# A change to a kernel

A Trainium2 kernel in Tile for eight cores. Each change is traced through the code before it is run; then its result is given, and at the end why.

## The inputs

From the reference program:

~~~python
kernel_name = 'mk_audio_tower_d1_tok_audfeat512_r4_3d3e04'
~~~

The reference program's inputs, by name, type and shape, before any split over the cores:

~~~text
x: bfloat16 [32, 375, 128]
L0_tok_W: bfloat16 [128, 640]
L0_tok_b: bfloat16 [128]
L0_tok_gamma: bfloat16 [128]
L0_tok_beta: bfloat16 [128]
L0_attn_Wqkv: bfloat16 [128, 384]
L0_attn_bqkv: bfloat16 [384]
L0_attn_Wout: bfloat16 [128, 128]
L0_attn_bout: bfloat16 [128]
L0_attn_ln_gamma: bfloat16 [128]
L0_attn_ln_beta: bfloat16 [128]
L0_attn_decay_logits: bfloat16 [8]
L0_ffn_gate_w: bfloat16 [8, 128]
L0_ffn_w1: bfloat16 [8, 128, 128]
L0_ffn_b1: bfloat16 [8, 128]
L0_ffn_w2: bfloat16 [8, 128, 128]
L0_ffn_b2: bfloat16 [8, 128]
L0_ffn_sw1: bfloat16 [128, 128]
L0_ffn_sb1: bfloat16 [128]
L0_ffn_sw2: bfloat16 [128, 128]
L0_ffn_sb2: bfloat16 [128]
~~~

## The kernel

This version passes the check below. Parts that the changes do not touch are left out, as marked.

~~~python
import random
from concourse import mybir
import concourse.bass as bass
from concourse.libnrt import PhysicalAddress, get_dma_mask_from_physical, logical_to_physical_core_id
F32 = mybir.dt.float32
BF = mybir.dt.bfloat16
AF = mybir.ActivationFunctionType
OP = mybir.AluOpType
AX = mybir.AxisListType
ET = mybir.EngineType
NB = 4
T = 371
TP = 384
EPS = 1e-5
def input_shard_spec():
    return {"x": (("core_a", "core_b", "hbm"), None, None)}
class Graph:
    NBANK = 7
    TICK = 3413.0
    def __init__(self):
        self.ops = []
        self.writers = {}
        self.readers = {}
        self.psrefs = {}
        self.bank = {}
    def op(self, eng, dur, fn, r=(), w=(), ps=(), lat=0, bias=0, alt=(), cols=None, after=()):
        i = len(self.ops)
        deps = set(after)
        for s in tuple(r) + tuple(ps):
            deps.update(self.writers.get(s, ()))
        for s in tuple(w):
            deps.update(self.writers.get(s, ()))
            deps.update(self.readers.get(s, ()))
        for s in r:
            self.readers.setdefault(s, set()).add(i)
        for s in tuple(w) + (tuple(ps) if eng == "PE" else ()):
            self.writers.setdefault(s, set()).add(i)
        for s in ps:
            self.psrefs.setdefault(s, set()).add(i)
        ch = [(eng, dur, fn)] + list(alt)
        self.ops.append(dict(ch=ch, deps=sorted(deps), ps=tuple(ps), lat=lat, bias=bias, after=after,
                             cols=dur * 1.2 if cols is None else cols))
        return i
    @staticmethod
    def hop(a, b):
        if a == b:
            return 0 if a == "PE" else 130
        if a == "PE":
            return 200
        if b == "PE":
            return 175
        return 150
    def schedule(self, gain, win, seed=0, jitter=0.0):
        rng = random.Random(seed)
        n = len(self.ops)
        succ = [[] for _ in range(n)]
        for i, o in enumerate(self.ops):
            for d in o["deps"]:
                succ[d].append(i)
        cp = [0.0] * n
        for i in range(n - 1, -1, -1):
            o = self.ops[i]
            cp[i] = o["ch"][0][1] * (0.6 if o["ch"][0][0] == "PE" else 1.0) + max(
                [(o["lat"] or self.hop(o["ch"][0][0], self.ops[s]["ch"][0][0])) + cp[s] for s in succ[i]], default=0)
        pri = [cp[i] + gain * self.ops[i]["bias"] + rng.uniform(-jitter, jitter) for i in range(n)]
        left = [len(o["deps"]) for o in self.ops]
# ... lines 67 to 75 left out
        while ready:
# ... lines 77 to 123 left out
            free[eng] = end
            done[i] = (end, eng, o["lat"])
            for s in o["ps"]:
                psleft[s] -= 1
                if not psleft[s]:
                    banks[held.pop(s)] = end + (175 if eng != "PE" else 0)
            ready.discard(i)
            order.append((t, i, c, fill))
            for s in succ[i]:
                left[s] -= 1
                if not left[s]:
                    ready.add(s)
        assert len(order) == n
        return max(d[0] for d in done), order, bankof
    def emit(self, trials, filler):
        best = None
        for tr in trials:
            res = self.schedule(*tr)
            if best is None or res[0] < best[0]:
                best = res
        self.bank = best[2]
        for t, i, c, fill in best[1]:
            for _ in range(fill):
                filler()
            self.ops[i]["ch"][c][2]()
        return best[0]
def kernel(tc, ins, outs):
    nc = tc.nc
    out = outs[0]
    V, S, G, P = nc.vector, nc.scalar, nc.gpsimd, nc.tensor
    x = ins["x"]
    g = Graph()
    op = g.op
    with (
        tc.sbuf_pool(name="const", bufs=1) as cp,
        tc.psum_pool(name="ps", bufs=1) as pp,
        tc.tile_pool(name="dr", bufs=1, space=bass.MemoryType.DRAM) as dr,
    ):
        S.preload_act_table_set("natural_log_exp_and_others")
        banks = [pp.tile([128, 512], F32, name=f"bank{k}") for k in range(8)]
        fz = cp.tile([128, 256], BF, name="fz")
        def ps(sym, p, shape, dt=F32):
            ap = banks[g.bank[sym]][:]
            if dt is BF:
                ap = ap.bitcast(BF)
            n = 1
            for d in shape:
                n *= d
            ap = ap[0:p, 0:n]
            if len(shape) == 2:
                ap = ap.rearrange("p (a b) -> p a b", b=shape[1])
            elif len(shape) == 3:
                ap = ap.rearrange("p (a b c) -> p a b c", b=shape[1], c=shape[2])
            return ap
        def sb(name, shape, dt=BF):
            return cp.tile(shape, dt, name=name)
        def row(name):
            return ins[name][:].rearrange("(o c) -> o c", o=1)
        x_sb = sb("x_sb", [125, NB, 3, 128])
        wt_raw = sb("wt_raw", [128, 640])
        vecA = sb("vecA", [3, 128])
        vecs = sb("vecs", [32, 128])
        wqkv_raw = sb("wqkv_raw", [128, 384])
        wout_raw = sb("wout_raw", [128, 128])
        bvrow = sb("bvrow", [1, 128])
        gam3 = sb("gam3", [3, 128])
        dec_bc = sb("dec_bc", [128, 8])
        w1 = sb("w1", [128, 9, 128])
        w2 = sb("w2", [128, 9, 128])
        b2 = sb("b2", [9, 128])
        ident = sb("ident", [128, 128])
        ones_row = sb("ones_row", [1, 128])
        ocol = sb("ocol", [128, 1])
        mask01 = sb("mask01", [128, 128])
        cmat = sb("cmat", [128, 128])
        bmask = sb("bmask", [128, 8, 17])
        emask = sb("emask", [128, 2], F32)
        sel = sb("sel", [3, 3, 128])
        selg = sb("selg", [3, 3, 128])
        sel9 = sb("sel9", [9, 8, 128])
        tix = sb("tix", [128, 3, 8], F32)
        lbase = sb("lbase", [128, 8], F32)
        lnb = sb("lnb", [128, 8], F32)
        lt0 = sb("lt0", [128, 3, 8], F32)
        LT = sb("LT", [128, 3, 8], F32)
        epst = sb("epst", [128, 3, 8], F32)
        LTb = sb("LTb", [128, 3, 8, 16])
        WT = sb("WT", [128, 5, 128])
        colA = sb("colA", [128, 4], F32)
        cols = sb("cols", [128, 32], F32)
        colk = sb("colk", [128, 1], F32)
        r = sb("r", [128, NB, TP])
        bst = sb("bst", [128, NB, 6], F32)
        xT = sb("xT", [128, NB, 375])
        mv = sb("mv", [128, 2], F32)
        wq = sb("wq", [128, 384])
        rs_ = sb("rs_", [128, 1], F32)
        wz = sb("wz", [128, 128])
# ... lines 222 to 231 left out
        xi = []
        def dma(q, eng, o, i, r=(), w=(), lat=2200, bias=0):
            k = op(q, 400, lambda: eng.dma_start(out=o, in_=i), r=r, w=w, lat=lat, bias=bias,
                   after=() if bias or q != "SP" else tuple(xi))
            if bias and q == "SP":
                xi.append(k)
        with tc.collective(replica_groups=[list(range(8))], shared_outs=[allst[:], land[:]], sems=1 + NB) as cc:
            for b in range(0, NB, 2):
                dma("SP", nc.sync, x_sb[:, b:b + 2], xv[:, b:b + 2], w=[f"x{b}", f"x{b + 1}"], bias=99)
            dma("ACT", S, wt_raw[:], ins["L0_tok_W"][:, :], w=["wt"], lat=2500, bias=99)
            dma("ACT", S, vecA[0:1, :], row("L0_tok_b"), w=["vecA0"])
            dma("SP", nc.sync, vecA[1:2, :], row("L0_tok_gamma"), w=["vecA1"])
            dma("SP", nc.sync, vecA[2:3, :], row("L0_tok_beta"), w=["vecA2"])
            op("DVE", 80, lambda: V.memset(vecs[:], 0.0), w=["vecs"])
            VS = []
            def vload(a, b, src):
                VS.append(f"vecs{a}")
                dma("SP", nc.sync, vecs[a:b, :], src, r=["vecs"], w=[f"vecs{a}"])
            vload(3, 5, ins["L0_attn_bqkv"][0:256].rearrange("(o c) -> o c", o=2))
            vload(23, 24, row("L0_attn_ln_beta"))
            dma("SP", nc.sync, wqkv_raw[:], ins["L0_attn_Wqkv"][:, :], w=["wqkvr"])
            vload(22, 23, row("L0_attn_bout"))
            vload(14, 22, ins["L0_ffn_gate_w"][:, :])
            dma("SP", nc.sync, bvrow[:], ins["L0_attn_bqkv"][256:384].rearrange("(o c) -> o c", o=1), w=["bvrow"])
            dma("SP", nc.sync, wout_raw[:], ins["L0_attn_Wout"][:, :], w=["woutr"])
            vload(5, 6, row("L0_ffn_sb1"))
            vload(6, 14, ins["L0_ffn_b1"][:, :])
            dma("SP", nc.sync, w1[:, 0:8], ins["L0_ffn_w1"][:, :, :].rearrange("e h f -> h e f"), w=["w1"], lat=4000)
            dma("SP", nc.sync, w1[:, 8], ins["L0_ffn_sw1"][:, :], w=["w1s"])
            dma("SP", nc.sync, w2[:, 0:8], ins["L0_ffn_w2"][:, :, :].rearrange("e f h -> f e h"), w=["w2"], lat=4000)
            dma("SP", nc.sync, w2[:, 8], ins["L0_ffn_sw2"][:, :], w=["w2s"])
            dma("SP", nc.sync, b2[0:8, :], ins["L0_ffn_b2"][:, :], w=["b2"])
            dma("SP", nc.sync, b2[8:9, :], row("L0_ffn_sb2"), w=["b2s"])
            def mk_ident():
                G.memset(ident[:], 1.0)
                G.affine_select(out=ident[:], in_=ident[:], compare_op=OP.is_equal, fill=0.0, base=0,
                                pattern=[[1, 128]], channel_multiplier=-1)
            op("POOL", 400, mk_ident, w=["ident"])
            op("POOL", 600, lambda: G.dma_start(out=dec_bc[:], in_=ins["L0_attn_decay_logits"][:].partition_broadcast(128)),
               w=["dec"], lat=2500)
            op("POOL", 600, lambda: G.dma_start(out=gam3[:], in_=ins["L0_attn_ln_gamma"][:].partition_broadcast(3)),
               w=["gam3"], lat=2500)
            op("DVE", 80, lambda: V.memset(r[:, :, T:TP], 0.0), w=["rpad"])
            op("DVE", 150, lambda: V.memset(ones_row[:], 1.0), w=["ones_row"])
            op("DVE", 20, lambda: V.memset(ocol[:], 1.0 / 128), w=["ocol"])
            op("DVE", 20, lambda: V.memset(epsc[:], EPS), w=["epsc"])
            def mk_mask():
                G.memset(mask01[:], 1.0)
                G.affine_select(out=mask01[:], in_=mask01[:], compare_op=OP.is_ge, fill=0.0, base=0,
                                pattern=[[1, 128]], channel_multiplier=-1)
            op("POOL", 400, mk_mask, w=["mask01"])
            def mk_bmask():
                G.memset(bmask[:], 1.0)
                G.affine_select(out=bmask[:], in_=bmask[:], compare_op=OP.is_ge, fill=0.0, base=0,
                                pattern=[[-16, 8], [0, 17]], channel_multiplier=1)
                G.affine_select(out=bmask[:], in_=bmask[:], compare_op=OP.is_ge, fill=0.0, base=15,
                                pattern=[[16, 8], [0, 17]], channel_multiplier=-1)
            op("POOL", 750, mk_bmask, w=["bmask"])
            def mk_emask():
                for w in range(2):
                    V.tensor_reduce(out=emask[:, w:w + 1], in_=bmask[:, w:8:2, 0:1].rearrange("p h o -> p o h"),
                                    op=OP.add, axis=AX.X)
            op("DVE", 150, mk_emask, r=["bmask", "bst0"], w=["emask"])
            op("DVE", 110, lambda: V.tensor_scalar(cmat[:], ident[:], -1.0 / 128, None, OP.add), r=["ident"], w=["cmat"])
            op("DVE", 470, lambda: V.tensor_copy(sel[:], ident[0:3, 0:3].unsqueeze(2).to_broadcast([3, 3, 128])),
               r=["ident", "bst0"], w=["sel"])
            op("POOL", 2000, lambda: G.tensor_copy(sel9[:], ident[0:9, 0:8].unsqueeze(2).to_broadcast([9, 8, 128])),
               r=["ident", "allst"], w=["sel9"])
            op("DVE", 280, lambda: V.tensor_tensor(selg[:], sel[:], gam3[:].unsqueeze(1).to_broadcast([3, 3, 128]), OP.mult),
               r=["sel", "gam3"], w=["selg"])
            op("POOL", 110, lambda: G.iota(tix[:], pattern=[[128, 3], [0, 8]], base=0, channel_multiplier=1,
                                           allow_small_or_imprecise_dtypes=True), w=["tix"])
            op("ACT", 100, lambda: S.activation(lbase[:], dec_bc[:], AF.Exp, scale=-1.0), r=["dec", "bst0"], w=["lbase"])
            op("ACT", 100, lambda: S.activation(lnb[:], lbase[:], AF.Ln, bias=1.0), r=["lbase"], w=["lnb"])
            op("DVE", 100, lambda: V.tensor_tensor(lt0[:], tix[:], lnb[:].unsqueeze(1).to_broadcast([128, 3, 8]), OP.mult),
               r=["tix", "lnb"], w=["lt0"])
            op("ACT", 110, lambda: S.activation(LT[:], lt0[:], AF.Exp), r=["lt0"], w=["LT"])
            op("DVE", 85, lambda: V.tensor_scalar(epst[:], LT[:], 4.0 * EPS, None, OP.mult), r=["LT"], w=["epst"])
            op("DVE", 280, lambda: V.tensor_copy(LTb[:], LT[:].unsqueeze(3).to_broadcast([128, 3, 8, 16])),
               r=["LT"], w=["LTb"])
            def t_w():
                pw = ps("pw", 128, [5, 128], BF)
                for i in range(5):
                    P.transpose(pw[:, i, :], wt_raw[:, i * 128:(i + 1) * 128], ident[:])
            op("PE", 540, t_w, r=["wt", "ident"], ps=["pw"], bias=20)
            op("DVE", 400, lambda: V.tensor_copy(WT[:], ps("pw", 128, [5, 128], BF)), ps=["pw"], w=["WT"], bias=20)
            op("PE", 30, lambda: P.transpose(ps("pva", 128, [4], BF)[:, 0:3], vecA[:], ident[0:3, 0:3]),
               r=["vecA0", "vecA1", "vecA2", "ident"], ps=["pva"])
            op("DVE", 80, lambda: V.tensor_copy(colA[:, 0:3], ps("pva", 128, [4], BF)[:, 0:3]), ps=["pva"], w=["colA"])
            op("PE", 30, lambda: P.transpose(ps("pv", 128, [32], BF), vecs[:], ident[0:32, 0:32]),
               r=VS + ["ident", "r1"], ps=["pv"])
            op("DVE", 100, lambda: V.tensor_copy(cols[:], ps("pv", 128, [32], BF)), ps=["pv"], w=["cols"])
            op("DVE", 70, lambda: V.tensor_scalar(colk[:], cols[:, 3:4], 1.0, None, OP.add), r=["cols"], w=["colk"])
            op("PE", 160, lambda: P.matmul(ps("pq", 128, [384]), cmat[:], wqkv_raw[:], start=True, stop=True),
               r=["cmat", "wqkvr", "r2"], ps=["pq"])
            op("ACT", 371, lambda: S.copy(wq[:], ps("pq", 128, [384])), ps=["pq"], w=["wq"], alt=[("DVE", 465, lambda: V.tensor_copy(wq[:], ps("pq", 128, [384])))])
            def mk_wz():
                V.tensor_reduce(out=rs_[:], in_=wout_raw[:], op=OP.add, axis=AX.X)
                V.tensor_scalar(rs_[:], rs_[:], 1.0 / 128, None, OP.mult)
                V.tensor_scalar(wz[:], wout_raw[:], rs_[:, 0:1], None, OP.subtract)
            op("DVE", 550, mk_wz, r=["woutr", "bst1"], w=["wz"])
            op("DVE", 80, lambda: V.tensor_copy(colb[:, 0:9], cols[:, 14:23]), r=["cols"], w=["colb"])
            op("PE", 30, lambda: P.matmul(ps("pgc", 128, [9]), cmat[:], colb[:, 0:9], start=True, stop=True),
               r=["cmat", "colb"], ps=["pgc"])
            def cp_g():
                V.tensor_copy(gateT[:], ps("pgc", 128, [9])[:, 0:8])
                V.tensor_copy(boc[:], ps("pgc", 128, [9])[:, 8:9])
            op("DVE", 150, cp_g, ps=["pgc"], w=["gateT", "boc"])
            for e in range(0, 9, 3):
                def mm_w1(e=e):
                    P.matmul(ps(f"pw1{e}", 128, [384]), cmat[:], w1[:, e:e + 3, :].rearrange("p e f -> p (e f)"),
                             start=True, stop=True)
                op("PE", 160, mm_w1, r=["w1", "w1s", "cmat", "r3"], ps=[f"pw1{e}"])
                op("ACT", 371, lambda e=e: S.copy(w1c[:, e:e + 3, :].rearrange("p e f -> p (e f)"), ps(f"pw1{e}", 128, [384])),
                   ps=[f"pw1{e}"], w=[f"w1c{e}"], alt=[("DVE", 465, lambda e=e: V.tensor_copy(
                       w1c[:, e:e + 3, :].rearrange("p e f -> p (e f)"), ps(f"pw1{e}", 128, [384])))])
            for b in range(NB):
                def t_x(b=b):
                    px = ps(f"px{b}", 128, [3, 128], BF)
                    for j in range(3):
                        P.transpose(px[:, j, 0:125], x_sb[:, b, j, :], ident[0:125, 0:125])
                op("PE", 320, t_x, r=[f"x{b}", "ident"], ps=[f"px{b}"], bias=20)
                def c_x(b=b):
                    o = xT[:, b, :].rearrange("f (p j) -> f p j", j=3)
                    i = ps(f"px{b}", 128, [3, 128], BF)[:, :, 0:125].rearrange("f j p -> f p j")
                    return o, i
                op("ACT", 363, lambda c_x=c_x: S.copy(*c_x()), alt=[("DVE", 455, lambda c_x=c_x: V.tensor_copy(*c_x()))], ps=[f"px{b}"], w=[f"xT{b}"], bias=20)
                def m_x(b=b):
                    ph = ps(f"ph{b}", 128, [T])
                    for i in range(5):
                        P.matmul(ph, WT[:, i, :], xT[:, b, i:i + T], start=(i == 0), stop=(i == 4))
# ... lines 363 to 366 left out
            def xchg():
                cc.remote_dma_broadcast_einops(allst[:], bst[:].rearrange("p b f -> p (b f)"), remote_sem=cc.sems[0],
                                               repeat="R p f -> S p R f")
                cc.wait_inc(cc.sems[0], 16, acquire=[allst[:]])
# ... lines 371 to 373 left out
            op("ACT", 100, lambda: S.activation(gv[:, 2:3], gv[:, 3:4], AF.Exp, scale=-0.5), r=["gv3"], w=["gv2"], bias=20)
            op("DVE", 70, lambda: V.tensor_scalar(gv[:, 1:2], mv[:, 0:1], -1.0, None, OP.mult), r=["mv"], w=["gv1"], bias=20)
            op("DVE", 70, lambda: V.tensor_tensor(ad[:, 0:1], gv[:, 2:3], colA[:, 1:2], OP.mult), r=["gv2", "colA"], w=["ad0"], bias=20)
            op("DVE", 70, lambda: V.scalar_tensor_tensor(ad[:, 1:2], ad[:, 0:1], gv[:, 1:2], colA[:, 2:3], OP.mult, OP.add),
               r=["ad0", "gv1", "colA"], w=["ad"], bias=20)
            op("DVE", 70, lambda: V.tensor_tensor(ad[:, 2:3], ad[:, 1:2], cols[:, 23:24], OP.add), r=["ad", "cols"], w=["ad2"])
            def batch(b):
                bi = NB - 1 - b
                N = lambda s: f"{s}.{b}"
                def t(name, shape, dt=BF):
                    return cp.tile(shape, dt, name=f"{name}_{b}")
                def o(eng, dur, fn, r=(), w=(), ps_=(), lat=0, alt=(), cols=None):
                    glob = {"ad", "cols", "colA", "colk", "ident", "ocol", "sel", "selg", "wq", "LT", "LTb", "epst", "bvrow",
                            "ones_row", "emask", "mask01", "bmask", "wz", "boc", "gateT", "w1c0", "w1c3", "w1c6", "w2", "w2s",
                            "b2", "b2s", "rpad", "ad0", "ad2", "r0", "sel9"}
                    f_ = lambda L: [s if s in glob else N(s) for s in L]
                    op(eng, dur, fn, r=f_(r), w=f_(w), ps=f_(ps_), lat=lat, bias=bi, alt=alt, cols=cols)
                def rstd_ops(src, n, p, name, srcsym):
                    lnv = t(name + "l", [p, n], F32)
                    rr = t(name, [p, n])
                    o("ACT", 96, lambda: S.activation(lnv[:], src, AF.Ln), r=[srcsym], w=[name + "l"])
                    o("ACT", 96, lambda: S.activation(rr[:], lnv[:], AF.Exp, scale=-0.5), r=[name + "l"], w=[name])
                    return rr
                def bcast_ops(rr, rsym, p, sl, slsym, name):
                    rT = t(name + "T", [3, p])
                    o("PE", 60, lambda: P.transpose(ps(N(name + "t"), 3, [p], BF), rr[:], ident[0:p, 0:p]),
                      r=[rsym, "ident"], ps_=[name + "t"])
                    o("DVE", 131, lambda: V.tensor_copy(rT[:], ps(N(name + "t"), 3, [p], BF)), ps_=[name + "t"], w=[name + "T"])
                    def f():
                        prs = ps(N(name), 128, [3, p])
                        for j in range(3):
                            P.matmul(prs[:, j, :], sl[:, j, :], rT[:], start=True, stop=True)
                    o("PE", 280, f, r=[name + "T", slsym], ps_=[name])
                    return lambda: ps(N(name), 128, [3 * p])
                def meanvar_ops(src, srcq, w, name, s1, s2):
                    ss = t(name + "s", [w, 3], F32)
                    ve = t(name + "v", [w, 3], F32)
                    def f():
                        pst = ps(N(name), w, [3, 2])
                        for j in range(3):
                            P.matmul(pst[:, j, 0:1], src[:, j * w:(j + 1) * w], ocol[:], start=True, stop=True)
                            P.matmul(pst[:, j, 1:2], srcq[:, j * w:(j + 1) * w], ocol[:], start=True, stop=True)
                    o("PE", 180, f, r=[s1, s2, "ocol"], ps_=[name], cols=6)
                    o("ACT", 75, lambda: S.activation(ss[:], ps(N(name), w, [3, 2])[:, :, 0], AF.Square), ps_=[name], w=[name + "s"])
                    o("DVE", 75, lambda: V.scalar_tensor_tensor(ve[:], ps(N(name), w, [3, 2])[:, :, 1], EPS, ss[:], OP.add, OP.subtract),
                      r=[name + "s"], ps_=[name], w=[name + "v"])
                    return ve[:]
                h = t("h", [128, TP])
                hr = t("hr", [128, 372])
                hq = t("hq", [128, TP])
                xh = t("xh", [128, TP])
                big1 = t("big1", [128, 9 * 372])
                E2 = big1[:, 0:2 * TP].rearrange("p (w t) -> p w t", w=2)
# ... lines 427 to 434 left out
                A = big2[:].rearrange("p (i j w t) -> p i j w t", j=3, i=4, w=2)
                hc = big2[:, 0:8 * 372].rearrange("p (e t) -> p e t", e=8)
                vp = t("vp", [128, 3, 8, 17])
                o("DVE", 85, lambda: V.tensor_copy(vp[:, :, :, 16], LT[:]), r=["LT"], w=["vp1"])
                o("DVE", 290, lambda: V.tensor_scalar(h[:], r[:, b, :], ad[:, 0:1], ad[:, 1:2], OP.mult, OP.add),
                  r=["ad", "ad0", "r", "rpad"], w=["h"],
                  alt=[("ACT", 510, lambda: S.activation(h[:], r[:, b, :], AF.Identity, scale=ad[:, 0:1], bias=ad[:, 1:2]))])
                o("DVE", 270, lambda: V.tensor_tensor(hq[:], h[:], h[:], OP.mult), r=["h"], w=["hq"],
                  alt=[("ACT", 415, lambda: S.activation(hq[:], h[:], AF.Square))])
                ve = meanvar_ops(h, hq, 128, "l1", "h", "hq")
                rs1 = rstd_ops(ve, 3, 128, "rs1", "l1v")
                prs = bcast_ops(rs1, "rs1", 128, sel, "sel", "b1")
                o("DVE", 470, lambda: V.tensor_tensor(xh[:], prs(), h[:], OP.mult), r=["h"], ps_=["b1"], w=["xh"])
                for w in (1, 0):
                    pn = f"pqk{w}"
                    o("PE", 320, lambda w=w, pn=pn: P.matmul(ps(N(pn), 128, [TP]), wq[:, w * 128:(w + 1) * 128], xh[:],
                                                            start=True, stop=True), r=["xh", "wq"], ps_=[pn])
                    o("ACT", 464, lambda w=w, pn=pn: S.activation(E2[:, w, :], ps(N(pn), 128, [TP]), AF.Exp,
                                                                  bias=cols[:, 3 + w:4 + w]), r=["cols"], ps_=[pn], w=[f"E{w}"])
                    o("DVE", 170, lambda w=w: V.tensor_scalar(Em[:, w, :], E2[:, w, :], 1.0, None, OP.min),
                      r=[f"E{w}"], w=[f"Em{w}"])
                    if w == 1:
                        o("ACT", 464, lambda w=w, pn=pn: S.activation(Rk, ps(N(pn), 128, [TP]), AF.Relu,
                                                                      bias=cols[:, 3 + w:4 + w]), r=["cols"], ps_=[pn], w=["Rk"])
                        o("POOL", 864, lambda: G.tensor_tensor(f[:, 1, :], Em[:, 1, :], Rk, OP.add), r=["Em1", "Rk"], w=["f1"],
                          alt=[("DVE", 270, lambda: V.tensor_tensor(f[:, 1, :], Em[:, 1, :], Rk, OP.add))])
                    else:
                        o("DVE", 530, lambda w=w, pn=pn: V.scalar_tensor_tensor(f[:, 0, :], ps(N(pn), 128, [TP]), colk[:, 0:1],
                                                                               Em[:, 0, :], OP.add, OP.max),
                          r=["Em0", "colk"], ps_=[pn], w=["f0"])
                def mm_v():
                    pvv = ps(N("pvv"), 128, [3, 128])
                    for j in range(3):
                        P.matmul(pvv[:, j, :], xh[:, j * 128:(j + 1) * 128], wq[:, 256:384], start=True, stop=False)
                        P.matmul(pvv[:, j, :], ones_row[:], bvrow[:], start=False, stop=True)
                o("PE", 900, mm_v, r=["xh", "wq", "ones_row", "bvrow"], ps_=["pvv"])
                o("DVE", 470, lambda: V.tensor_tensor(vp[:, :, :, 0:16],
                                                      ps(N("pvv"), 128, [3, 128]).rearrange("p j (h f) -> p j h f", f=16),
                                                      LTb[:], OP.mult), r=["LTb"], ps_=["pvv"], w=["vp"])
                for w in range(2):
                    o("DVE", 229, lambda w=w: V.tensor_scalar(qm[:, w, :], f[:, 0, :], emask[:, w:w + 1], None, OP.mult),
                      r=["f0", "emask"], w=[f"qm{w}"])
                def t_k():
                    pkt = ps(N("pkt"), 128, [2, 128], BF)
                    for j in range(2):
                        P.transpose(pkt[:, j, :], f[:, 1, j * 128:(j + 1) * 128], ident[:])
                o("PE", 214, t_k, r=["f1", "ident"], ps_=["pkt"])
                o("ACT", 264, lambda: S.copy(kt[:], ps(N("pkt"), 128, [2, 128], BF)), ps_=["pkt"], w=["kt"],
                  alt=[("DVE", 330, lambda: V.tensor_copy(kt[:], ps(N("pkt"), 128, [2, 128], BF)))])
                def mm_s():
                    pS = ps(N("pS"), 128, [2, 136])
                    v0 = vp[:, 0].rearrange("p h f -> p (h f)")
                    v1 = vp[:, 1].rearrange("p h f -> p (h f)")
                    P.matmul(pS[:, 0, :], kt[:, 0, :], v0, start=True, stop=True)
                    P.matmul(pS[:, 1, :], kt[:, 0, :], v0, start=True, stop=False)
                    P.matmul(pS[:, 1, :], kt[:, 1, :], v1, start=False, stop=True)
                o("PE", 330, mm_s, r=["kt", "vp", "vp1"], ps_=["pS"])
                o("DVE", 350, lambda: V.tensor_tensor(Sb[:], ps(N("pS"), 128, [2, 136]),
                                                      bmask[:].rearrange("p h f -> p (h f)").unsqueeze(1).to_broadcast([128, 2, 136]),
                                                      OP.mult), r=["bmask"], ps_=["pS"], w=["Sb"])
                for i, js in ((0, (0, 1)), (2, (0, 1)), (1, (0, 1)), (3, (0, 1)), (0, (2,)), (2, (2,)), (1, (2,)), (3, (2,))):
                    nj = len(js)
                    pn = f"pA{i}{js[0]}"
                    def mm_a(i=i, js=js, nj=nj, pn=pn):
                        pA = ps(N(pn), 128, [nj, 2, 128])
                        for k, j in enumerate(js):
                            P.matmul(pA[:, k], f[32 * i:32 * i + 32, 1, j * 128:(j + 1) * 128],
                                     qm[32 * i:32 * i + 32, :, j * 128:(j + 1) * 128], start=True, stop=True,
                                     tile_position=(32 * i, 0))
                    o("PE", 215 * nj, mm_a, r=["f1", "qm0", "qm1"], ps_=[pn])
                    mk = mask01[:].unsqueeze(1).to_broadcast([128, 2 * nj, 128])
                    Ao = A[:, i, js[0]:js[0] + nj].rearrange("p j w t -> p (j w) t")
                    An = [f"A{j}{i}" for j in js]
                    if i < 2:
                        o("DVE", 65 + 267 * nj, lambda Ao=Ao, pn=pn, mk=mk, nj=nj: V.tensor_tensor(
                            Ao, ps(N(pn), 128, [2 * nj, 128]), mk, OP.mult), r=["mask01"], ps_=[pn], w=An)
                    else:
                        at = t(f"at{i}{js[0]}", [128, 2 * nj, 128])
                        o("ACT", 51 + 214 * nj, lambda at=at, pn=pn, nj=nj: S.copy(at[:], ps(N(pn), 128, [2 * nj, 128])),
                          ps_=[pn], w=["at" + pn])
                        o("POOL", 90 + 530 * nj, lambda at=at, Ao=Ao, mk=mk: G.tensor_tensor(Ao, at[:], mk, OP.mult),
                          r=["mask01", "at" + pn], w=An,
                          alt=[("DVE", 65 + 135 * nj, lambda at=at, Ao=Ao, mk=mk: V.tensor_tensor(Ao, at[:], mk, OP.mult))])
                for j in range(3):
                    def mm_o(j=j):
                        po = ps(N("po"), 128, [24, 17]).rearrange("p (j h) f -> p j h f", h=8)
                        if j:
                            P.matmul(po[:, j].rearrange("p h f -> p (h f)"), f[:, 0, j * 128:(j + 1) * 128], Sb[:, j - 1, :],
                                     start=True, stop=False, skip_group_check=True)
                        for hd in range(8):
                            P.matmul(po[:, j, hd, :], A[:, hd // 2, j, hd % 2, :], vp[:, j, hd, :],
                                     start=(j == 0), stop=True, skip_group_check=True)
# ... lines 527 to 531 left out
                o("DVE", 95, lambda: V.tensor_tensor(den[:], pov()[:, :, :, 16], epst[:], OP.add), r=["epst"], ps_=["po"], w=["den"])
                o("DVE", 220, lambda: V.reciprocal(rec[:], den[:]), r=["den"], w=["rec"])
                o("DVE", 470, lambda: V.tensor_tensor(on[:], pov()[:, :, :, 0:16], rec[:].unsqueeze(3).to_broadcast([128, 3, 8, 16]),
                                                      OP.mult), r=["rec"], ps_=["po"], w=["on"])
                oT = t("oT", [128, TP])
                def t_o():
                    pot = ps(N("pot"), 128, [3, 128], BF)
                    for j in range(3):
                        P.transpose(pot[:, j, :], on[:, j].rearrange("p h f -> p (h f)"), ident[:])
                o("PE", 320, t_o, r=["on", "ident"], ps_=["pot"])
                o("ACT", 371, lambda: S.copy(oT[:], ps(N("pot"), 128, [3 * 128], BF)), ps_=["pot"], w=["oT"],
                  alt=[("DVE", 465, lambda: V.tensor_copy(oT[:], ps(N("pot"), 128, [3 * 128], BF)))])
                zs = t("zs", [128, 372])
                zq = t("zq", [128, 372])
                o("PE", 310, lambda: P.matmul(ps(N("pzz"), 128, [372]), wz[:], oT[:, 0:372], start=True, stop=True),
                  r=["wz", "oT"], ps_=["pzz"])
                o("ACT", 454, lambda: S.activation(zs[:], ps(N("pzz"), 128, [372]), AF.Identity, bias=boc[:, 0:1]),
                  r=["boc"], ps_=["pzz"], w=["zs"],
                  alt=[("DVE", 520, lambda: V.tensor_scalar(zs[:], ps(N("pzz"), 128, [372]), boc[:, 0:1], None, OP.add))])
                o("DVE", 263, lambda: V.tensor_tensor(zq[:], zs[:], zs[:], OP.mult), r=["zs"], w=["zq"],
                  alt=[("ACT", 405, lambda: S.activation(zq[:], zs[:], AF.Square))])
                def mm_zv():
                    pzv = ps(N("pzv"), 124, [3])
                    for j in range(3):
                        P.matmul(pzv[:, j:j + 1], zq[:, j * 124:(j + 1) * 124], ocol[:], start=True, stop=True)
                o("PE", 90, mm_zv, r=["zq", "ocol"], ps_=["pzv"])
                zv = t("zv", [124, 3], F32)
                o("DVE", 75, lambda: V.tensor_scalar(zv[:], ps(N("pzv"), 124, [3]), EPS, None, OP.add), ps_=["pzv"], w=["zv"])
# ... lines 560 to 564 left out
                o("DVE", 286, lambda: V.tensor_scalar(hr[:], r[:, b, 0:372], ad[:, 0:1], ad[:, 2:3], OP.mult, OP.add),
                  r=["ad2", "ad0", "r", "rpad"], w=["hr"])
                o("DVE", 460, lambda: V.tensor_tensor(t1[:], prz(), zs[:], OP.mult), r=["zs"], ps_=["b2c"], w=["t1"])
                o("DVE", 263, lambda: V.tensor_tensor(h2[:], t1[:], hr[:], OP.add), r=["t1", "hr"], w=["h2"])
                o("DVE", 263, lambda: V.tensor_tensor(h2q[:], h2[:], h2[:], OP.mult), r=["h2"], w=["h2q"],
                  alt=[("ACT", 405, lambda: S.activation(h2q[:], h2[:], AF.Square))])
                ve2 = meanvar_ops(h2, h2q, 124, "l2", "h2", "h2q")
                r2 = rstd_ops(ve2, 3, 124, "r2", "l2v")
                pr2 = bcast_ops(r2, "r2", 124, sel, "sel", "b3")
                x2 = t("x2", [128, 372])
                o("DVE", 460, lambda: V.tensor_tensor(x2[:], pr2(), h2[:], OP.mult), r=["h2"], ps_=["b3"], w=["x2"])
                def mm_g():
                    pg = ps(N("pg"), 124, [3, 8])
                    for j in range(3):
                        P.matmul(pg[:, j, :], x2[:, j * 124:(j + 1) * 124], gateT[:], start=True, stop=True)
                o("PE", 90, mm_g, r=["x2", "gateT"], ps_=["pg"])
                m8 = t("m8", [124, 3, 8], F32)
                dl = t("dl", [124, 3, 8], F32)
                ge = t("ge", [124, 3, 8], F32)
                ex = t("ex", [124, 3, 8], F32)
                em = t("em", [124, 3, 8], F32)
                zz = t("zz", [124, 2, 3], F32)
                dn = t("dn", [124, 3], F32)
                rd = t("rd", [124, 3], F32)
                cw = t("cw", [124, 3, 9])
                cT = t("cT", [9, 372])
                C = t("C", [128, 8, 372])
                cdr = dr.tile([8, 372], BF, name=f"cdr_{b}")
                o("DVE", 35, lambda: V.memset(cw[:], 1.0), r=["r"], w=["cw"])
                pgv = lambda: ps(N("pg"), 124, [3, 8])
                for j in range(3):
                    o("DVE", 73, lambda j=j: V.max(out=m8[:, j, :], in_=pgv()[:, j, :]), ps_=["pg"], w=[f"m8{j}"])
                ms = ["m80", "m81", "m82"]
                o("DVE", 94, lambda: V.tensor_tensor(dl[:], pgv(), m8[:, :, 0:1].to_broadcast([124, 3, 8]), OP.subtract),
                  r=ms, ps_=["pg"], w=["dl"])
                o("ACT", 113, lambda: S.activation(ex[:], dl[:], AF.Exp), r=["dl"], w=["ex"])
                o("DVE", 94, lambda: V.tensor_tensor(ge[:], pgv(), m8[:, :, 1:2].to_broadcast([124, 3, 8]), OP.is_ge),
                  r=ms, ps_=["pg"], w=["ge"])
                o("DVE", 94, lambda: V.tensor_tensor(em[:], ge[:], ex[:], OP.mult), r=["ge", "ex"], w=["em"])
                o("DVE", 94, lambda: V.tensor_reduce(out=zz[:, 0], in_=ex[:], op=OP.add, axis=AX.X), r=["ex"], w=["zz0"])
                o("DVE", 94, lambda: V.tensor_reduce(out=zz[:, 1], in_=em[:], op=OP.add, axis=AX.X), r=["em"], w=["zz1"])
                o("DVE", 72, lambda: V.scalar_tensor_tensor(dn[:], zz[:, 0], 1e-20, zz[:, 1], OP.mult, OP.add), r=["zz0", "zz1"], w=["dn"])
                o("DVE", 88, lambda: V.reciprocal(rd[:], dn[:]), r=["dn"], w=["rd"])
                o("DVE", 94, lambda: V.tensor_tensor(cw[:, :, 0:8], em[:], rd[:].unsqueeze(2).to_broadcast([124, 3, 8]), OP.mult),
                  r=["em", "rd"], w=["cw"])
                def t_c():
                    pct = ps(N("pct"), 9, [3, 124], BF)
                    for j in range(3):
                        P.transpose(pct[:, j, :], cw[:, j, :], ident[0:124, 0:124])
                o("PE", 320, t_c, r=["cw", "ident"], ps_=["pct"])
                o("ACT", 361, lambda: S.copy(cT[:], ps(N("pct"), 9, [372], BF)), ps_=["pct"], w=["cT"],
                  alt=[("DVE", 455, lambda: V.tensor_copy(cT[:], ps(N("pct"), 9, [372], BF)))])
                if b != NB - 1:
                    o("SP", 600, lambda: nc.sync.dma_start(out=cdr[:], in_=cT[0:8, :]), r=["cT"], w=["cdr"], lat=1900)
                    for hf in range(2):
                        o("SP", 600, lambda hf=hf: nc.sync.dma_start(
                            out=C[:, 4 * hf:4 * hf + 4].rearrange("p e t -> p (e t)"),
                            in_=cdr[4 * hf:4 * hf + 4].rearrange("e t -> (e t)").partition_broadcast(128)),
                          r=["cdr"], w=[f"C{hf}"], lat=2600 + 700 * hf)
                for e in (8, 0, 1, 2, 3, 4, 5, 6, 7):
                    pn = f"pz{e}"
                    o("PE", 310, lambda e=e, pn=pn: P.matmul(ps(N(pn), 128, [372]), w1c[:, e, :], x2[:], start=True, stop=True),
                      r=["x2", "w1c0", "w1c3", "w1c6"], ps_=[pn])
                    o("ACT", 454, lambda e=e, pn=pn: S.activation(h1[:, e, :], ps(N(pn), 128, [372]), AF.Relu,
                                                                  bias=cols[:, 6 + e:7 + e] if e < 8 else cols[:, 5:6]),
                      r=["cols"], ps_=[pn], w=[f"h1{e}"],
                      alt=[("DVE", 520, lambda e=e, pn=pn: V.tensor_scalar(h1[:, e, :], ps(N(pn), 128, [372]),
                                                                           cols[:, 6 + e:7 + e] if e < 8 else cols[:, 5:6], 0.0,
                                                                           OP.add, OP.max))])
                if b != NB - 1:
                    for e in range(0, 8, 2):
                        hcf = lambda en, e=e: en.tensor_tensor(hc[:, e:e + 2, :], h1[:, e:e + 2, :], C[:, e:e + 2, :], OP.mult)
                        o("DVE", 456, lambda hcf=hcf: hcf(V), r=[f"h1{e}", f"h1{e + 1}", f"C{e // 4}"], w=[f"hc{e}"],
                          alt=[("POOL", 1545, lambda hcf=hcf: hcf(G))])
                else:
                    for e in range(8):
                        pn = f"pC{e}"
                        o("PE", 310, lambda e=e, pn=pn: P.matmul(ps(N(pn), 128, [372]), sel9[:, e, :], cT[:], start=True, stop=True),
                          r=["cT", "sel9"], ps_=[pn], cols=26)
                        o("DVE", 455, lambda e=e, pn=pn: V.tensor_tensor(hc[:, e, :], ps(N(pn), 128, [372]), h1[:, e, :], OP.mult),
                          r=[f"h1{e}"], ps_=[pn], w=[f"hc{e}"])
                tv = lambda ap: ap.rearrange("p (t j) -> p j t", j=3)
                def py1():
                    py = ps(N("py"), 124, [3, 128])
                    for j in range(3):
                        P.matmul(py[:, j, :], tv(h2[:])[:, j, :], ident[:], start=(j == 0), stop=False, skip_group_check=True)
                        P.matmul(py[:, j, :], tv(h1[:, 8, :])[:, j, :], w2[:, 8, :], start=False, stop=False, skip_group_check=True)
                        P.matmul(py[:, j, :], tv(cT[:])[:, j, :], b2[:], start=False, stop=False, skip_group_check=True)
                o("PE", 960, py1, r=["h2", "h18", "cT", "ident", "w2", "w2s", "b2", "b2s"], ps_=["py"])
                for e in range(8):
                    def py2(e=e):
                        py = ps(N("py"), 124, [3, 128])
                        for j in range(3):
                            P.matmul(py[:, j, :], tv(hc[:, e, :])[:, j, :], w2[:, e, :], start=False,
                                     stop=(e == 7), skip_group_check=True)
                    o("PE", 320, py2, r=[f"hc{e // 2 * 2}" if b != NB - 1 else f"hc{e}", "w2"], ps_=["py"])
                ob = land[:, b, 0]
                o("ACT", 371, lambda: S.copy(ob, ps(N("py"), 124, [3, 128])), ps_=["py"], w=["ob"])
                o("POOL", 250, lambda: send(b, ob), r=["ob"], w=["sent"], lat=5000)
            def send(b, ob):
                for arm in tc.SwitchCoreId([ET.Pool], n=128):
                    me = arm.logical % 8
                    lg0 = arm.logical - me
                    dst = logical_to_physical_core_id(lg0, arm.node_id_4, trn_type="TRN2")
                    if me != 0:
                        pa = PhysicalAddress.from_phys(dst, node_id=arm.node_id_4)
                        cc.remote_dma(land[:, b, me], ob, remote_sem=cc.sems[1 + b], pid=pa.pnc, routing_id=pa.rid,
                                      dma_engine_mask=get_dma_mask_from_physical(arm.pa.phys, dst))
            def recv(b):
                ov = out[:, :, :].rearrange("(r b) t c -> b t r c", b=NB)[b]
                for arm in tc.SwitchCoreId([ET.Pool, ET.SP], n=128):
                    me = arm.logical % 8
                    lg0 = arm.logical - me
                    if me == 0:
                        dst = logical_to_physical_core_id(lg0, arm.node_id_4, trn_type="TRN2")
                        n = 0
                        for q in range(1, 8):
                            src = logical_to_physical_core_id(lg0 + q, arm.node_id_4, trn_type="TRN2")
                            n += bin(get_dma_mask_from_physical(src, dst)).count("1")
                        om = ov[0:369].rearrange("(p j) r c -> p r j c", j=3)
                        ot = ov[369:371].rearrange("(p j) r c -> p r j c", j=2)
                        cc.wait_inc(cc.sems[1 + b], n, acquire=[land[:, b]])
                        nc.sync.dma_start(out=om, in_=land[0:123, b])
                        nc.sync.dma_start(out=ot, in_=land[123:124, b, :, 0:2])
            V.memset(fz[:], 0.0)
            filler = lambda: P.matmul(banks[7][:, 0:256], fz[:, 0:128], fz[:], start=True, stop=True)
            for b in range(NB):
                g.op("PE", 0, lambda: None, r=[f"r{b}"], w=[f"r.{b}"])
                batch(b)
            for b in range(NB):
                op("SP", 1200, lambda b=b: recv(b), r=[f"sent.{b}"] + [f"C1.{k}" for k in range(NB - 1)], w=[f"done.{b}"], bias=-9)
            for _ in range(10):
                filler()
            trials = [(4000, 60)]
            pred = g.emit(trials, filler)
~~~

## The check

Each version is built for the chip and then run in the instruction-level simulator with its race detector on. The run must end, and the outputs must be finite and agree with the reference within bounds. A version can fail by a data race, a semaphore race, a deadlock, NaN or inf, wrong values, a read of memory that it has not written, or a refusal by the build. The simulator fills memory that was never written with NaN and refuses most reads of bytes that still belong to an earlier tile. Tile gives a tile its slot at its first write; tiles of one tag take their slots in the order in which the code first writes them, while other ready work may be reordered; a deadlock over slots is found when the kernel is built.

## Change 1, to the kernel above

~~~diff
--- before.py
+++ after.py
@@ -38,7 +38,7 @@
         for s in ps:
             self.psrefs.setdefault(s, set()).add(i)
         ch = [(eng, dur, fn)] + list(alt)
-        self.ops.append(dict(ch=ch, deps=sorted(deps), ps=tuple(ps), lat=lat, bias=bias, after=after,
+        self.ops.append(dict(lab=f"{w}{ps}", ch=ch, deps=sorted(deps), ps=tuple(ps), lat=lat, bias=bias, after=after,
                              cols=dur * 1.2 if cols is None else cols))
         return i
     @staticmethod
@@ -145,8 +145,9 @@
         for t, i, c, fill in best[1]:
             for _ in range(fill):
                 filler()
-            self.ops[i]["ch"][c][2]()
-        return best[0]
+            ret = self.ops[i]["ch"][c][2]()
+            print("EMIT", int(t), int(self.ops[i]["ch"][c][1]), self.ops[i]["ch"][c][0], fill, getattr(getattr(ret, "ins", ret), "name", None), self.ops[i]["lab"])
+        print("PRED", best[0]); return best[0]
 def kernel(tc, ins, outs):
     nc = tc.nc
     out = outs[0]
@@ -185,22 +186,22 @@
         vecs = sb("vecs", [32, 128])
         wqkv_raw = sb("wqkv_raw", [128, 384])
         wout_raw = sb("wout_raw", [128, 128])
-        bvrow = sb("bvrow", [1, 128])
-        gam3 = sb("gam3", [3, 128])
+        bvrow = sb("bvrow", [128, 128])
+        gam3 = sb("gam3", [128, 128])
         dec_bc = sb("dec_bc", [128, 8])
         w1 = sb("w1", [128, 9, 128])
         w2 = sb("w2", [128, 9, 128])
-        b2 = sb("b2", [9, 128])
+        b2 = sb("b2", [128, 128])
         ident = sb("ident", [128, 128])
-        ones_row = sb("ones_row", [1, 128])
+        ones_row = sb("ones_row", [128, 128])
         ocol = sb("ocol", [128, 1])
         mask01 = sb("mask01", [128, 128])
         cmat = sb("cmat", [128, 128])
         bmask = sb("bmask", [128, 8, 17])
         emask = sb("emask", [128, 2], F32)
-        sel = sb("sel", [3, 3, 128])
-        selg = sb("selg", [3, 3, 128])
-        sel9 = sb("sel9", [9, 8, 128])
+        sel = sb("sel", [128, 3, 128])
+        selg = sb("selg", [128, 3, 128])
+        sel9 = sb("sel9", [128, 8, 128])
         tix = sb("tix", [128, 3, 8], F32)
         lbase = sb("lbase", [128, 8], F32)
         lnb = sb("lnb", [128, 8], F32)
@@ -243,6 +244,8 @@
             dma("SP", nc.sync, vecA[1:2, :], row("L0_tok_gamma"), w=["vecA1"])
             dma("SP", nc.sync, vecA[2:3, :], row("L0_tok_beta"), w=["vecA2"])
             op("DVE", 80, lambda: V.memset(vecs[:], 0.0), w=["vecs"])
+            op("DVE", 80, lambda: V.memset(bvrow[:], 0.0), w=["bvz"])
+            op("DVE", 80, lambda: V.memset(b2[:], 0.0), w=["b2z"])
             VS = []
             def vload(a, b, src):
                 VS.append(f"vecs{a}")
@@ -252,7 +255,7 @@
             dma("SP", nc.sync, wqkv_raw[:], ins["L0_attn_Wqkv"][:, :], w=["wqkvr"])
             vload(22, 23, row("L0_attn_bout"))
             vload(14, 22, ins["L0_ffn_gate_w"][:, :])
-            dma("SP", nc.sync, bvrow[:], ins["L0_attn_bqkv"][256:384].rearrange("(o c) -> o c", o=1), w=["bvrow"])
+            dma("SP", nc.sync, bvrow[0:1, :], ins["L0_attn_bqkv"][256:384].rearrange("(o c) -> o c", o=1), r=["bvz"], w=["bvrow"])
             dma("SP", nc.sync, wout_raw[:], ins["L0_attn_Wout"][:, :], w=["woutr"])
             vload(5, 6, row("L0_ffn_sb1"))
             vload(6, 14, ins["L0_ffn_b1"][:, :])
@@ -260,8 +263,8 @@
             dma("SP", nc.sync, w1[:, 8], ins["L0_ffn_sw1"][:, :], w=["w1s"])
             dma("SP", nc.sync, w2[:, 0:8], ins["L0_ffn_w2"][:, :, :].rearrange("e f h -> f e h"), w=["w2"], lat=4000)
             dma("SP", nc.sync, w2[:, 8], ins["L0_ffn_sw2"][:, :], w=["w2s"])
-            dma("SP", nc.sync, b2[0:8, :], ins["L0_ffn_b2"][:, :], w=["b2"])
-            dma("SP", nc.sync, b2[8:9, :], row("L0_ffn_sb2"), w=["b2s"])
+            dma("SP", nc.sync, b2[0:8, :], ins["L0_ffn_b2"][:, :], r=["b2z"], w=["b2"])
+            dma("SP", nc.sync, b2[8:9, :], row("L0_ffn_sb2"), r=["b2z"], w=["b2s"])
             def mk_ident():
                 G.memset(ident[:], 1.0)
                 G.affine_select(out=ident[:], in_=ident[:], compare_op=OP.is_equal, fill=0.0, base=0,
@@ -269,7 +272,7 @@
             op("POOL", 400, mk_ident, w=["ident"])
             op("POOL", 600, lambda: G.dma_start(out=dec_bc[:], in_=ins["L0_attn_decay_logits"][:].partition_broadcast(128)),
                w=["dec"], lat=2500)
-            op("POOL", 600, lambda: G.dma_start(out=gam3[:], in_=ins["L0_attn_ln_gamma"][:].partition_broadcast(3)),
+            op("POOL", 600, lambda: G.dma_start(out=gam3[:], in_=ins["L0_attn_ln_gamma"][:].partition_broadcast(128)),
                w=["gam3"], lat=2500)
             op("DVE", 80, lambda: V.memset(r[:, :, T:TP], 0.0), w=["rpad"])
             op("DVE", 150, lambda: V.memset(ones_row[:], 1.0), w=["ones_row"])
@@ -293,11 +296,11 @@
                                     op=OP.add, axis=AX.X)
             op("DVE", 150, mk_emask, r=["bmask", "bst0"], w=["emask"])
             op("DVE", 110, lambda: V.tensor_scalar(cmat[:], ident[:], -1.0 / 128, None, OP.add), r=["ident"], w=["cmat"])
-            op("DVE", 470, lambda: V.tensor_copy(sel[:], ident[0:3, 0:3].unsqueeze(2).to_broadcast([3, 3, 128])),
+            op("DVE", 470, lambda: V.tensor_copy(sel[:], ident[:, 0:3].unsqueeze(2).to_broadcast([128, 3, 128])),
                r=["ident", "bst0"], w=["sel"])
-            op("POOL", 2000, lambda: G.tensor_copy(sel9[:], ident[0:9, 0:8].unsqueeze(2).to_broadcast([9, 8, 128])),
+            op("POOL", 2000, lambda: G.tensor_copy(sel9[:], ident[:, 0:8].unsqueeze(2).to_broadcast([128, 8, 128])),
                r=["ident", "allst"], w=["sel9"])
-            op("DVE", 280, lambda: V.tensor_tensor(selg[:], sel[:], gam3[:].unsqueeze(1).to_broadcast([3, 3, 128]), OP.mult),
+            op("DVE", 280, lambda: V.tensor_tensor(selg[:], sel[:], gam3[:].unsqueeze(1).to_broadcast([128, 3, 128]), OP.mult),
                r=["sel", "gam3"], w=["selg"])
             op("POOL", 110, lambda: G.iota(tix[:], pattern=[[128, 3], [0, 8]], base=0, channel_multiplier=1,
                                            allow_small_or_imprecise_dtypes=True), w=["tix"])
@@ -395,10 +398,11 @@
                     o("ACT", 96, lambda: S.activation(rr[:], lnv[:], AF.Exp, scale=-0.5), r=[name + "l"], w=[name])
                     return rr
                 def bcast_ops(rr, rsym, p, sl, slsym, name):
-                    rT = t(name + "T", [3, p])
+                    rT = t(name + "T", [128, p])
+                    o("POOL", 140, lambda: G.memset(rT[:], 0.0), w=[name + "T"])
                     o("PE", 60, lambda: P.transpose(ps(N(name + "t"), 3, [p], BF), rr[:], ident[0:p, 0:p]),
                       r=[rsym, "ident"], ps_=[name + "t"])
-                    o("DVE", 131, lambda: V.tensor_copy(rT[:], ps(N(name + "t"), 3, [p], BF)), ps_=[name + "t"], w=[name + "T"])
+                    o("DVE", 131, lambda: V.tensor_copy(rT[0:3], ps(N(name + "t"), 3, [p], BF)), ps_=[name + "t"], w=[name + "T"])
                     def f():
                         prs = ps(N(name), 128, [3, p])
                         for j in range(3):
@@ -467,7 +471,7 @@
                     for j in range(3):
                         P.matmul(pvv[:, j, :], xh[:, j * 128:(j + 1) * 128], wq[:, 256:384], start=True, stop=False)
                         P.matmul(pvv[:, j, :], ones_row[:], bvrow[:], start=False, stop=True)
-                o("PE", 900, mm_v, r=["xh", "wq", "ones_row", "bvrow"], ps_=["pvv"])
+                o("PE", 660, mm_v, r=["xh", "wq", "ones_row", "bvrow"], ps_=["pvv"])
                 o("DVE", 470, lambda: V.tensor_tensor(vp[:, :, :, 0:16],
                                                       ps(N("pvv"), 128, [3, 128]).rearrange("p j (h f) -> p j h f", f=16),
                                                       LTb[:], OP.mult), r=["LTb"], ps_=["pvv"], w=["vp"])
@@ -501,7 +505,7 @@
                             P.matmul(pA[:, k], f[32 * i:32 * i + 32, 1, j * 128:(j + 1) * 128],
                                      qm[32 * i:32 * i + 32, :, j * 128:(j + 1) * 128], start=True, stop=True,
                                      tile_position=(32 * i, 0))
-                    o("PE", 215 * nj, mm_a, r=["f1", "qm0", "qm1"], ps_=[pn])
+                    o("PE", 215 * nj, mm_a, r=["f1", "qm0", "qm1"], ps_=[pn], cols=64 * nj)
                     mk = mask01[:].unsqueeze(1).to_broadcast([128, 2 * nj, 128])
                     Ao = A[:, i, js[0]:js[0] + nj].rearrange("p j w t -> p (j w) t")
                     An = [f"A{j}{i}" for j in js]
@@ -587,7 +591,8 @@
                 dn = t("dn", [124, 3], F32)
                 rd = t("rd", [124, 3], F32)
                 cw = t("cw", [124, 3, 9])
-                cT = t("cT", [9, 372])
+                cT = t("cT", [128, 372])
+                o("POOL", 400, lambda: G.memset(cT[:], 0.0), w=["cT"])
                 C = t("C", [128, 8, 372])
                 cdr = dr.tile([8, 372], BF, name=f"cdr_{b}")
                 o("DVE", 35, lambda: V.memset(cw[:], 1.0), r=["r"], w=["cw"])
@@ -612,8 +617,8 @@
                     for j in range(3):
                         P.transpose(pct[:, j, :], cw[:, j, :], ident[0:124, 0:124])
                 o("PE", 320, t_c, r=["cw", "ident"], ps_=["pct"])
-                o("ACT", 361, lambda: S.copy(cT[:], ps(N("pct"), 9, [372], BF)), ps_=["pct"], w=["cT"],
-                  alt=[("DVE", 455, lambda: V.tensor_copy(cT[:], ps(N("pct"), 9, [372], BF)))])
+                o("ACT", 361, lambda: S.copy(cT[0:9], ps(N("pct"), 9, [372], BF)), ps_=["pct"], w=["cT"],
+                  alt=[("DVE", 455, lambda: V.tensor_copy(cT[0:9], ps(N("pct"), 9, [372], BF)))])
                 if b != NB - 1:
                     o("SP", 600, lambda: nc.sync.dma_start(out=cdr[:], in_=cT[0:8, :]), r=["cT"], w=["cdr"], lat=1900)
                     for hf in range(2):
@@ -640,7 +645,7 @@
                     for e in range(8):
                         pn = f"pC{e}"
                         o("PE", 310, lambda e=e, pn=pn: P.matmul(ps(N(pn), 128, [372]), sel9[:, e, :], cT[:], start=True, stop=True),
-                          r=["cT", "sel9"], ps_=[pn], cols=26)
+                          r=["cT", "sel9"], ps_=[pn])
                         o("DVE", 455, lambda e=e, pn=pn: V.tensor_tensor(hc[:, e, :], ps(N(pn), 128, [372]), h1[:, e, :], OP.mult),
                           r=[f"h1{e}"], ps_=[pn], w=[f"hc{e}"])
                 tv = lambda ap: ap.rearrange("p (t j) -> p j t", j=3)
@@ -695,5 +700,5 @@
                 op("SP", 1200, lambda b=b: recv(b), r=[f"sent.{b}"] + [f"C1.{k}" for k in range(NB - 1)], w=[f"done.{b}"], bias=-9)
             for _ in range(10):
                 filler()
-            trials = [(4000, 60)]
+            trials = [(gn, wn) for gn in (0, 1000, 2000, 4000, 6000, 8000, 12000) for wn in (20, 60, 150)]
             pred = g.emit(trials, filler)
~~~

### Trace

1. The diff, hunk by hunk.
 - `op`: each record gains `lab=f"{w}{ps}"`, a string.
 - `emit`: the callable's return goes into `ret`, a line is printed per op, and `best[0]` is printed and returned.
 - Tiles `bvrow`, `gam3`, `b2`, `ones_row`, `sel`, `selg`, `sel9` go from 1, 3 or 9 partitions to 128; free sizes stay.
 - Two DVE memsets, symbols `bvz` and `b2z`; the DMAs into `bvrow[0:1]`, `b2[0:8]`, `b2[8:9]` read those symbols.
 - The `gam3` DMA broadcasts to 128 partitions; `sel`, `sel9`, `selg` are built from all rows of `ident`.
 - `rT` becomes [128, p] with a Pool memset; the copy writes `rT[0:3]`.
 - `mm_v` duration 660; `mm_a` gains `cols=64 * nj`; the `pC` matmul loses `cols=26`.
 - `cT` becomes [128, 372] with a Pool memset; the copy writes `cT[0:9]`.
 - `trials` grows from one pair to 7 × 3 = 21.

2. Printing. Can the print fail where an op returns nothing? `mk_ident` returns None: `getattr(None, "ins", None)` is None, then `getattr(None, "name", None)` is None. The zero-length op `lambda: None` takes the same path. For an instruction result both lookups have fallbacks. `ch[c][1]` is the duration in both `(eng, dur, fn)` and the alt tuples, so `int` holds. Each callable is still called exactly once.

3. Space. Do the taller tiles cost SBUF? The reservation is bytes per partition across all 128, whatever `shape[0]` is. `sel9` was 8 × 128 × 2 = 2048 bytes per partition and remains so; `rT` is 256 or 248 bytes, `cT` 744, as before. Growth is zero.

4. `bvrow` and `ones_row`. Contraction is now over 128 rows. `V.memset(bvrow[:], 0.0)` covers all rows, and the DMA then writes row 0. Order: the DMA has `r=["bvz"]`, and the memset op is recorded earlier, so `deps` contains it and emission puts the memset first. The program's dependency tracking then sees a write after a write on the tile and supplies the wait from DVE to the SP queue. `ones_row` is all ones on 128 rows. The product is 1·bv + 127 × 1·0, the same bias. `mm_v` reads symbol `bvrow`, whose writer is the DMA, which follows the zeroing.

5. `b2`. Memset on all 128 rows, then rows 0 to 7 and row 8 by DMA, both with `r=["b2z"]`. `py1` reads `b2` and `b2s`. Rows 9 to 127 are zero and no DMA touches them. The moving operand is [128, 128]; the stationary `tv(cT[:])[:, j, :]` is [128, 124] with step 3. Partition counts match at 128.

6. `sel`, `selg`, `sel9`. `ident[:, 0:3].unsqueeze(2)` broadcast to [128, 3, 128] gives sel[p, j, :] = 1 only when p = j; rows 3 to 127 are zeros. `ident` is wholly written by the Pool memset and `affine_select`, and the op reads symbol `ident`. `gam3` is filled on 128 partitions by the broadcast DMA, so selg rows 3 and up are 0 × finite = 0, not NaN. Both inputs of that `tensor_tensor` start at partition 0; the Trainium skill ties the vector-engine hang to two SBUF inputs starting in different quadrants, which does not arise. sel9[p, e, :] is 1 only at p = e, with e up to 7. The Pool copy of it reads `ident`, which Pool wrote: row p depends on row p only, and the tracked dependency covers the rest.

7. `rT`, by hand for batch 0, name `b1`. `t("b1T", [128, 128])`; Pool op with `w=["b1T"]`, mapped to `b1T.0`. Next the PE transpose into PSUM rows 0 to 2, then the DVE copy with `w=["b1T"]`. In `op`, a write collects `self.writers` of that symbol, so the copy depends on the memset. Could the memset come after the copy and erase it? No: the dependency runs memset to copy. The matmul has `r=[name + "T"]`, so both writers are in its `deps`. The shape `ps(..., 3, [p], BF)` matches `rT[0:3]`. For `b2c` and `b3`, p = 124 where the 124-wide form is used; memset and copy cover the width. Symbols `b1T`, `b2cT`, `b3T` are not in `glob`, so batches do not mix. The `b2c` call sits in left-out lines, but it goes through the same printed function; its last argument must supply a 128-row `sl`, and `sel` and `selg` both do.
 The output is sum over p of sel[p, j, m]·rT[p, n] = rT[j, n]; rows 3 and up give 0·0.

8. `cT`, for batch 3. Memset Pool `w=["cT"]`; the `pct` copy, on ACT or DVE, writes `cT[0:9]` with `w=["cT"]` and so follows. `pC` reads `cT` with `sel9[:, e, :]` of 128 × 128 into [128, 372] fp32, 1488 bytes, inside one 2 KiB bank. For batches 0 to 2 the store reads `cT[0:8, :]`, and `py1` reads all rows. Rows 9 to 127 are zero from the memset. Row 8 is the ones column of `cw`, so `sb2` still enters. All writes here are SBUF, so the Pool memsets touch no PSUM; partitions start at 0.

9. Pool neighbours. Could an added memset stand behind a Pool wait that needs it? `xchg` waits for other cores' statistics broadcasts, and those depend on `bst`, not on `rT` or `cT`. `recv` on core 0 waits on sends by cores 1 to 7; those cores do not wait in `recv`, since the wait sits under `me == 0`. So a memset behind either is delayed, not trapped.

10. Schedule choice (partly left out: schedule). The 21 trials include (4000, 60), but the costs and the added ops may select another order. Does another order expose a missing edge? Emission is a topological order. The aliased `big2` holds `A`, then `hc`: `hc` needs `h1`, which needs `x2`, `h2` and `po`, whose matmuls read `A`. `E2` in `big1` is consumed on the way to the same `po`. `recv` carries `C1.k` edges, so SP loads of `C` stand before it in every order. `po` accumulation stays ordered, because PE ops put `ps` symbols in `writers`.

11. Could some trial starve of banks? Long holders are `po` and `py`, which need other banks while held. Within a batch `py1` needs `h2`, which follows the readers of `po`, so at most four are held over four batches, against `NBANK = 7`. Other symbols end with readers that mostly need no new bank. One exception: `pqk` readers need `cols`, produced through `pv`, which depends only on `r1` and the `vecs` loads, while `pqk` comes after the exchange. How the hidden lines treat a stall is not shown. Residual doubt, no failure.

12. `cols` edits feed the model in `schedule`. More or fewer fillers write `banks[7]`, outside the 7 scheduled banks, with `fz` memset beforehand.

13. Forecast. Every widened contraction has zeros or finite values on all added rows. The riskiest new access is the 128-row read of `rT` and `cT`, closed by memset and copy sharing one written symbol, so the matmul follows both. The remaining risk lies in a newly selected schedule. A pass is expected.

Verdict before the run: it passes the check (chance of passing: 87 in 100).

### Result

The version passed the check.

## Why change 1 passed

A near version read memory that it had not written, or went out of bounds:

~~~text
concourse.bass_interp.WorkerFailure: Worker process crashed during simulation: 1 (exit code 1), 2 (exit code 1), 3 (exit code 1), 4 (exit code 1), 5 (exit code 1), 6 (exit code 1), 7 (exit code 1), 8 (exit code 1)
Worker 1 raised RuntimeError: Attempt to read data for sbuf tensor b2_123 (id: 18) accessed memory that's partially uninitialized
(The other workers' errors are in this exception's `raised`, and on stderr.)
~~~

From that version to this one (the hunks that bear on the fault; 9 others are left out):

~~~diff
--- before.py
+++ after.py
@@ -193,5 +194,5 @@
         b2 = sb("b2", [128, 128])
         ident = sb("ident", [128, 128])
-        ones_row = sb("ones_row", [1, 128])
+        ones_row = sb("ones_row", [128, 128])
         ocol = sb("ocol", [128, 1])
         mask01 = sb("mask01", [128, 128])
@@ -244,4 +245,6 @@
             dma("SP", nc.sync, vecA[2:3, :], row("L0_tok_beta"), w=["vecA2"])
             op("DVE", 80, lambda: V.memset(vecs[:], 0.0), w=["vecs"])
+            op("DVE", 80, lambda: V.memset(bvrow[:], 0.0), w=["bvz"])
+            op("DVE", 80, lambda: V.memset(b2[:], 0.0), w=["b2z"])
             VS = []
             def vload(a, b, src):
~~~

The change lets `py1` contract over 128 rows: `P.matmul(py[:, j, :], tv(cT[:])[:, j, :], b2[:], ...)` now reads all of `b2 = sb("b2", [128, 128])`. The two DMAs fill only `b2[0:8, :]` and `b2[8:9, :]`, so 119 rows, 9 to 127, have no other writer.

`op("DVE", 80, lambda: V.memset(b2[:], 0.0), w=["b2z"])` writes them. Both DMAs carry `r=["b2z"]`, so the zeroing is emitted first and cannot wipe the loaded biases. `py1` reads `b2` and `b2s`, the DMAs' symbols, and so follows both. `cT` is likewise zeroed before `cT[0:9]` is filled, so the added products are 0 times 0.

The near version already had the 128-row `b2`, and no printed hunk changes its DMA lines; the `b2` memset is among the added lines. Its message names `b2_123` as "partially uninitialized", which fits nine written rows of 128. The reading instruction is not named; it is likely the `py1` matmul, the only printed read of `b2`. The deciding rule comes from the check and the message: the simulator refuses a plain matmul's read of SBUF memory never written. The old 9-row `b2` was safe because its DMAs covered every row.

On a chip. No chip run of this version is shown, and a pass in the simulator leaves that open.

The trace in hindsight. The forecast was right. Step 5 decided it: memset on all rows, then rows 0 to 8 by DMA; step 13 ranked `rT` and `cT` as riskier.

Step 7: "its last argument must supply a 128-row `sl`": `sl` is the fourth of six; the last is `name`.

Step 9: "a memset behind either is delayed": by default `cc.wait_inc` holds no engine; later accesses to `allst` or `land` wait.

Step 10: "SP loads of `C` stand before it in every order": the edges name `C1` only; other batches' `C0` are not covered.

Step 11: "depends only on `r1` and the `vecs` loads": `pv` also reads `ident`. "One exception" is too few: the `pC` readers need `h1`, filled through the `pz` banks, and the `pzz` reader needs `boc`, filled through `pgc`.

Steps 7, 10, 11 and 12 rested partly on left-out lines; no printed line shows what `schedule` does with `cols`. The pass settles step 11's bank doubt for the schedule chosen.

To carry over. When a matmul operand is widened to more partitions than its DMAs fill, check that every added row has a writer ordered before the matmul and, where that writer also covers the rows that the DMAs fill, before those DMAs.
